# Per-slot semaphores and per-expert loads for the broadcast gate ring, with one packed-operand load moved in the sync engine's schedule

A Trainium2 kernel in raw Bass, reviewed for correctness before it was run.

## The reference

~~~python
import numpy as np
import jax
import jax.numpy as jnp
def _softmax(x, axis=-1):
    return jax.nn.softmax(x, axis=axis)
def _gelu(x):
    return jax.nn.gelu(x, approximate=True)
def _silu(x):
    return jax.nn.silu(x)
def _sigmoid(x):
    return jax.nn.sigmoid(x)
def _layernorm(x, axis=-1, eps=1e-05):
    m = jnp.mean(x, axis=axis, keepdims=True)
    v = jnp.var(x, axis=axis, keepdims=True)
    return (x - m) / jnp.sqrt(v + eps)
def _scatter_add(tgt, idx, src, axis=0):
    return tgt.at[idx].add(src)
def _segment_sum(src, seg, n):
    return jax.ops.segment_sum(src, seg, n)
kernel_name = 'mk_macaron_d1_jaxref_r8_dacf1b'
def setup_inputs(seed: int=0):
    np.random.seed(seed)
    _w = jnp.asarray
    def _L0_attn_setup():
        import jax, jax.numpy as jnp
        import numpy as np
        D_MODEL = 128
        NUM_HEADS = 16
        SEG = 64
        DIL = 4
        HEAD_DIM = D_MODEL // NUM_HEADS
        key = jax.random.key(seed)
        ks = jax.random.split(key, 5)
        B, S = (4, 512)
        sc = D_MODEL ** (-0.5)
        def w(k):
            return jax.random.normal(k, (D_MODEL, D_MODEL), jnp.float32) * sc
        z = jnp.zeros((D_MODEL,), jnp.float32)
        return {'x': jax.random.normal(ks[0], (B, S, D_MODEL), jnp.float32), 'Wq': w(ks[1]), 'bq': z, 'Wk': w(ks[2]), 'bk': z, 'Wv': w(ks[3]), 'bv': z, 'Wo': w(ks[4]), 'bo': z}
    _L0_attn_in = _L0_attn_setup()
    def _L0_ffn_setup():
        import jax, jax.numpy as jnp
        import numpy as np
        DIM, HEADS, EXPERTS, DFF = (128, 16, 8, 512)
        EPS = 1e-05
        def layernorm(x, g, b):
            mu = jnp.mean(x, -1, keepdims=True)
            var = jnp.mean(jnp.square(x - mu), -1, keepdims=True)
            return (x - mu) * jax.lax.rsqrt(var + EPS) * g + b
        key = jax.random.key(seed)
        ks = jax.random.split(key, 12)
        s = lambda d: 1.0 / np.sqrt(d)
        return {'x': jax.random.normal(ks[0], (2, 256, DIM), jnp.float32), 'conv_w': jax.random.normal(ks[1], (DIM, DIM, 3), jnp.float32) * s(DIM * 3), 'conv_b': jnp.zeros((DIM,), jnp.float32), 'wqkv': jax.random.normal(ks[2], (3 * DIM, DIM), jnp.float32) * s(DIM), 'bqkv': jnp.zeros((3 * DIM,), jnp.float32), 'wo': jax.random.normal(ks[3], (DIM, DIM), jnp.float32) * s(DIM), 'bo': jnp.zeros((DIM,), jnp.float32), 'ln1_g': jnp.ones((DIM,), jnp.float32), 'ln1_b': jnp.zeros((DIM,), jnp.float32), 'gate_w': jax.random.normal(ks[4], (DIM, EXPERTS), jnp.float32) * s(DIM), 'gate_b': jnp.zeros((EXPERTS,), jnp.float32), 'w1': jax.random.normal(ks[5], (EXPERTS, DIM, DFF), jnp.float32) * s(DIM), 'b1': jnp.zeros((EXPERTS, DFF), jnp.float32), 'w2': jax.random.normal(ks[6], (EXPERTS, DFF, DIM), jnp.float32) * s(DFF), 'b2': jnp.zeros((EXPERTS, DIM), jnp.float32), 'ln2_g': jnp.ones((DIM,), jnp.float32), 'ln2_b': jnp.zeros((DIM,), jnp.float32)}
    _L0_ffn_in = _L0_ffn_setup()
    _d = {'L0_attn_x': _L0_attn_in['x'], 'L0_attn_Wq': _L0_attn_in['Wq'], 'L0_attn_bq': _L0_attn_in['bq'], 'L0_attn_Wk': _L0_attn_in['Wk'], 'L0_attn_bk': _L0_attn_in['bk'], 'L0_attn_Wv': _L0_attn_in['Wv'], 'L0_attn_bv': _L0_attn_in['bv'], 'L0_attn_Wo': _L0_attn_in['Wo'], 'L0_attn_bo': _L0_attn_in['bo'], 'L0_ffn_conv_w': _L0_ffn_in['conv_w'], 'L0_ffn_conv_b': _L0_ffn_in['conv_b'], 'L0_ffn_wqkv': _L0_ffn_in['wqkv'], 'L0_ffn_bqkv': _L0_ffn_in['bqkv'], 'L0_ffn_wo': _L0_ffn_in['wo'], 'L0_ffn_bo': _L0_ffn_in['bo'], 'L0_ffn_ln1_g': _L0_ffn_in['ln1_g'], 'L0_ffn_ln1_b': _L0_ffn_in['ln1_b'], 'L0_ffn_gate_w': _L0_ffn_in['gate_w'], 'L0_ffn_gate_b': _L0_ffn_in['gate_b'], 'L0_ffn_w1': _L0_ffn_in['w1'], 'L0_ffn_b1': _L0_ffn_in['b1'], 'L0_ffn_w2': _L0_ffn_in['w2'], 'L0_ffn_b2': _L0_ffn_in['b2'], 'L0_ffn_ln2_g': _L0_ffn_in['ln2_g'], 'L0_ffn_ln2_b': _L0_ffn_in['ln2_b']}
    _x0 = _d['L0_attn_x']
    _d['L0_attn_x'] = jax.random.normal(jax.random.fold_in(jax.random.key(seed), 1), (8, 512, 128), dtype=_x0.dtype)
    del _x0
    return _d
def reference(L0_attn_x, L0_attn_Wq, L0_attn_bq, L0_attn_Wk, L0_attn_bk, L0_attn_Wv, L0_attn_bv, L0_attn_Wo, L0_attn_bo, L0_ffn_conv_w, L0_ffn_conv_b, L0_ffn_wqkv, L0_ffn_bqkv, L0_ffn_wo, L0_ffn_bo, L0_ffn_ln1_g, L0_ffn_ln1_b, L0_ffn_gate_w, L0_ffn_gate_b, L0_ffn_w1, L0_ffn_b1, L0_ffn_w2, L0_ffn_b2, L0_ffn_ln2_g, L0_ffn_ln2_b):
    def _L0_attn_ref(x, Wq, bq, Wk, bk, Wv, bv, Wo, bo):
        import jax, jax.numpy as jnp
        import numpy as np
        D_MODEL = 128
        NUM_HEADS = 16
        SEG = 64
        DIL = 4
        HEAD_DIM = D_MODEL // NUM_HEADS
        B, S, D = x.shape
        H, hd, seg, r = (NUM_HEADS, HEAD_DIM, SEG, DIL)
        scaling = hd ** (-0.5)
        Q = x @ Wq + bq
        K = x @ Wk + bk
        V = x @ Wv + bv
        pad = -S % seg
        if pad:
            Q = jnp.pad(Q, ((0, 0), (0, pad), (0, 0)))
            K = jnp.pad(K, ((0, 0), (0, pad), (0, 0)))
            V = jnp.pad(V, ((0, 0), (0, pad), (0, 0)))
        n = (S + pad) // seg
        sd = seg // r
        def split(t):
            return t.reshape(B, n, sd, r, H, hd)
        offs = jnp.arange(H) % r
        hidx = jnp.arange(H)
        Qs = split(Q)[:, :, :, offs, hidx, :]
        Ks = split(K)[:, :, :, offs, hidx, :]
        Vs = split(V)[:, :, :, offs, hidx, :]
        scores = jnp.einsum('bnshd,bnshd->bnsh', Qs, Ks) * scaling
        probs = jax.nn.softmax(scores, axis=2)
        attn = probs[..., None] * Vs
        out = jnp.zeros((B, n, sd, r, H, hd), x.dtype)
        out = out.at[:, :, :, offs, hidx, :].set(attn)
        out = out.reshape(B, n * seg, D)[:, :S]
        return out @ Wo + bo
    def _L0_ffn_ref(x, conv_w, conv_b, wqkv, bqkv, wo, bo, ln1_g, ln1_b, gate_w, gate_b, w1, b1, w2, b2, ln2_g, ln2_b):
        import jax, jax.numpy as jnp
        import numpy as np
        DIM, HEADS, EXPERTS, DFF = (128, 16, 8, 512)
        EPS = 1e-05
        def layernorm(x, g, b):
            mu = jnp.mean(x, -1, keepdims=True)
            var = jnp.mean(jnp.square(x - mu), -1, keepdims=True)
            return (x - mu) * jax.lax.rsqrt(var + EPS) * g + b
        B, S, D = x.shape
        H, dh = (HEADS, D // HEADS)
        xt = jnp.transpose(x, (0, 2, 1))
        xt = jax.lax.conv_general_dilated(xt, conv_w, (1,), [(1, 1)], dimension_numbers=('NCH', 'OIH', 'NCH'))
        x = jnp.transpose(xt + conv_b[None, :, None], (0, 2, 1))
        qkv = x @ wqkv.T + bqkv
        q, k, v = jnp.split(qkv, 3, axis=-1)
        q = q.reshape(B, S, H, dh).transpose(0, 2, 1, 3)
        k = k.reshape(B, S, H, dh).transpose(0, 2, 1, 3)
        v = v.reshape(B, S, H, dh).transpose(0, 2, 1, 3)
        scores = jnp.einsum('bhqd,bhkd->bhqk', q, k) / jnp.sqrt(jnp.float32(dh))
        attn = jax.nn.softmax(scores, axis=-1)
        ctx = jnp.einsum('bhqk,bhkd->bhqd', attn, v)
        ctx = ctx.transpose(0, 2, 1, 3).reshape(B, S, D)
        attn_out = ctx @ wo.T + bo
        x = layernorm(x + attn_out, ln1_g, ln1_b)
        probs = jax.nn.softmax(x @ gate_w + gate_b, axis=-1)
        h = jax.nn.relu(jnp.einsum('bsd,edf->bsef', x, w1) + b1)
        y = jnp.einsum('bsef,efd->bsed', h, w2) + b2
        moe_out = jnp.einsum('bse,bsed->bsd', probs, y)
        x = layernorm(x + moe_out, ln2_g, ln2_b)
        return x
    x = L0_attn_x
    x = x + 0.5 * _L0_ffn_ref(_layernorm(x, axis=-1), L0_ffn_conv_w, L0_ffn_conv_b, L0_ffn_wqkv, L0_ffn_bqkv, L0_ffn_wo, L0_ffn_bo, L0_ffn_ln1_g, L0_ffn_ln1_b, L0_ffn_gate_w, L0_ffn_gate_b, L0_ffn_w1, L0_ffn_b1, L0_ffn_w2, L0_ffn_b2, L0_ffn_ln2_g, L0_ffn_ln2_b)
    x = x + _L0_attn_ref(_layernorm(x, axis=-1), L0_attn_Wq, L0_attn_bq, L0_attn_Wk, L0_attn_bk, L0_attn_Wv, L0_attn_bv, L0_attn_Wo, L0_attn_bo)
    x = x + 0.5 * _L0_ffn_ref(_layernorm(x, axis=-1), L0_ffn_conv_w, L0_ffn_conv_b, L0_ffn_wqkv, L0_ffn_bqkv, L0_ffn_wo, L0_ffn_bo, L0_ffn_ln1_g, L0_ffn_ln1_b, L0_ffn_gate_w, L0_ffn_gate_b, L0_ffn_w1, L0_ffn_b1, L0_ffn_w2, L0_ffn_b2, L0_ffn_ln2_g, L0_ffn_ln2_b)
    return x
_drawn_inputs = setup_inputs
def setup_inputs(seed=0):
    import zlib
    import numpy as np
    out = dict(_drawn_inputs(seed))
    spreads = {'L0_attn_bq': (0.0, 2.0),
     'L0_attn_bk': (0.0, 0.8),
     'L0_attn_bv': (0.0, 0.8),
     'L0_attn_bo': (0.0, 0.1),
     'L0_ffn_conv_b': (0.0, 0.1),
     'L0_ffn_bqkv': (0.0, 0.1),
     'L0_ffn_bo': (0.0, 0.1),
     'L0_ffn_ln1_g': (1.0, 0.2),
     'L0_ffn_ln1_b': (0.0, 0.1),
     'L0_ffn_gate_b': (0.0, 0.417),
     'L0_ffn_b1': (0.0, 0.354),
     'L0_ffn_b2': (0.0, 0.269),
     'L0_ffn_ln2_g': (1.0, 0.2),
     'L0_ffn_ln2_b': (0.0, 0.1)}
    factors = {}
    for name, (base, spread) in spreads.items():
        noise = np.random.default_rng([zlib.crc32(name.encode()), seed]).standard_normal(out[name].shape)
        drawn = base * np.exp(spread * noise) if base else spread * noise
        out[name] = jnp.asarray(drawn.astype(out[name].dtype))
    for name, factor in factors.items():
        out[name] = (out[name] * factor).astype(out[name].dtype)
    return out
~~~

## The kernel before

This version passed the check below.

Parts that the change does not touch are left out, as marked.

~~~python
from contextlib import ExitStack
import numpy as np
import concourse.bass as bass
from concourse import mybir
ALU = mybir.AluOpType
ACT = mybir.ActivationFunctionType
AX = mybir.AxisListType
F32 = mybir.dt.float32
F32R = mybir.dt.float32r
BF16 = mybir.dt.bfloat16
B, S, D = 8, 512, 128
H, DH = 16, 8
E, FF = 8, 512
TC = S // 128
FC = FF // 128
G, HG = 4, 4
SEG, DIL = 64, 4
EPS = 1e-5
SCALE = float(DH) ** -0.5
UNITS = 2 * B
PART_OF_ROW = ((0, 0, 0, 1, 1, 2), (0, 1, 2, 0, 1, 0))
PAIRS = len(PART_OF_ROW[0])
RUNS_OF_PARTS = (((0, 3, 0, 0), (3, 2, 1, 0), (5, 1, 2, 1)), ((0, 3, 0, 1), (3, 2, 0, 1), (5, 1, 0, 1)))
PACK_LOADS = 16 * 6
SCORE_ROWS = 96
MAX_ROW = 96
TWO_ONES = float(np.array([0x3F803F80], np.uint32).view(np.float32)[0])
TICKS = 64
P2_AT = 24
PV_LAG = 5
EXPERTS_AT = 112
DOWN_LAG = 6
RING = 4
GATE_RING = 4
MID_FIRST = 6
class Unit:
    def __init__(self, number, parity):
        self.n, self.parity = number, parity
    def count(self, per_unit, k):
        return per_unit * self.n + k
def wait(eng, sem, value):
    if isinstance(value, int) and value <= 0:
        return
    eng.wait_ge(sem, value)
def macaron(nc, x, Wq, bq, Wk, bk, Wv, bv, Wo, bo, conv_w, conv_b, wqkv, bqkv, wo, bo2, ln1_g, ln1_b,
            gate_w, gate_b, w1, b1, w2, b2, ln2_g, ln2_b, out):
    with ExitStack() as ctx:
        def sb(name, shape, dt=F32):
            return ctx.enter_context(nc.sbuf_tensor(name, shape, dt))
        def psum(name):
            return ctx.enter_context(nc.psum_tensor(name, [128, 512], F32))
        def sem(name):
            return ctx.enter_context(nc.semaphore(name))
# ... lines 54 to 67 left out
        NV = E * FC + 8 + E
# ... lines 69 to 85 left out
        V = [sb(f"V{p}", [128, TC, H, DH + 1]) for p in range(2)]
# ... lines 87 to 93 left out
        x1h, x1l = sb("x1h", [128, S], F32R), sb("x1l", [128, S], F32R)
        lg, lg2, eg = sb("lg", [128, TC, E]), sb("lg2", [128, TC, E]), sb("eg", [128, TC, E])
        gmax, gsum, ginv = sb("gmax", [128, TC]), sb("gsum", [128, TC]), sb("ginv", [128, TC])
        gate = [sb(f"gate{p}", [128, TC, E]) for p in range(2)]
        gateT = sb("gateT", [E, S])
        hid = sb("hid", [128, 2, S])
        hidh, hidl = sb("hidh", [128, RING, S], F32R), sb("hidl", [128, RING, S], F32R)
        gate_b128 = sb("gate_b128", [128, GATE_RING, S])
        gated = sb("gated", [128, S])
        yacc = [sb(f"yacc{p}", [128, S]) for p in range(2)]
        zn = x1n
        m_xn = sb("m_xn", [128, S])
        mxh, mxl = xh[:, 1:S + 1], xl[:, 1:S + 1]
        mq = rest
        NSG = S // SEG
        mmax, msum, minv, mwt = (sb(n, [128, NSG, DIL]) for n in ("mmax", "msum", "minv", "mwt"))
        ln = {k: (sb(f"{k}_st", [128, TC, 6]), sb(f"{k}_mv", [128, TC, 2]), sb(f"{k}_ve", [128, TC]),
                  sb(f"{k}_rs", [128, TC])) for k in ("f", "c", "e", "m")}
        turned_vec, turned_conv, turned_qkv, turned_wo = score1[0], score1[1], score2[0], score2[1]
        stage = probs[:].rearrange("p a j q -> p (a j q)")
        conv_raw = stage[:, 0:3 * D].rearrange("p (i j) -> p i j", j=3)
        wqkv_raw = stage[:, 3 * D:6 * D].rearrange("p (j i) -> p j i", j=3)
        mws = stage[:, 6 * D:9 * D].rearrange("p (j i) -> p j i", j=3)
        wo_raw = stage[:, 9 * D:10 * D]
        vec_rows = stage[0:NV, 10 * D:11 * D]
        dram = [nc.dram_tensor(f"{n}_dram", [3, DH, H, S], BF16).ap() for n in ("q_parts", "k_parts")]
        stream = nc.dram_tensor("stream_dram", [B, S, D], F32).ap()
        gate_dram = nc.dram_tensor("gate_dram", [E, S], F32).ap()
        s = {}
        for n in """
            ld_x ld_vec ld_small ld_conv ld_qkv ld_wo ld_mid ld_bc
            zero_v k_zero pack_zero ident0 ident_ready held_dve held_sp consts pads_zero heads0 heads1 heads_ready mask_ready g2_half
            set_vT set_cols set_cT set_ch set_cl set_qT set_qh set_ql set_oT set_mh set_ml
            set_wh set_wl
            f_bn f_mv f_ve f_rs c_bn c_mv c_ve c_rs e_bn e_mv e_ve e_rs m_bn m_mv m_ve m_rs
            f_xn f_xT f_xh f_xl f_conv f_c f_ch f_cl f_qk f_p1 f_r1 f_p2 f_p3 f_v f_vs parts_out pack_in
            a_s1 a_max a_nmT a_m1 a_r1 a_m2 a_m3 a_m_in a_s2 a_exp a_pv a_ctx a_ctxT a_rden a_norm
            c_cT c_cTs c_x1 c_x1p c_xn c_xnT c_x1h c_x1f c_x1l gate_out gate_in
            c_gate f_in e_in e_stored m_in m_in2 m_stored c_lg c_gmax c_lg2 c_eg c_gsum c_ginv c_pr c_prT c_prTs
            h_mm h_hi h_full h_lo h_lo_alone y_mm y_gated y_acc
            e_T e_t e_zn e_zg e_zb e_x
            m_xn m_xT m_xh m_xl m_q m_mq m_k m_qk m_s m_max m_sc m_ex m_sum m_inv m_wt m_w m_v m_o m_out m_t
            m_x
        """.split():
            assert n not in s, n
            s[n] = sem(n)
        def col(k):
            return cols[:, k:k + 1]
        def chunk(ap, c):
            return ap[:, c * 128:(c + 1) * 128]
        def rows_of(dram, b):
            at = dram[b:b + 1] if isinstance(b, int) else dram[bass.ds(b, 1)]
            return at.rearrange("a (c p) d -> p (a c) d", p=128)
        def chunks(tile):
            return tile[:].rearrange("p (c d) -> p c d", c=TC)
        s["ld_w"] = [sem(f"ld_w{k}") for k in range(GATE_RING)]
        LAST_UNIT = UNITS - 1
        misc_uses = sorted(
            [(17 + 16 * g - TICKS * b, b, "a_m3r", 4, g + 1) for g, b in ((0, 0), (1, 0), (2, 0), (3, 1))]
            + [(44 + 16 * g - TICKS * b, b, "a_norm", 4, g + 1) for g, b in ((0, 0), (1, 0), (2, 1), (3, 1))]
            + [(32, 1, "c_cTs", 1, 1), (34, 1, "c_x1p", 1, 1), (46, 1, "c_x1h", 1, 1), (50, 1, "c_lg", 1, 1),
               (54, 1, "c_prTs", 1, 1), (55, 2, "e_t", 1, 1)]
            + [(26, -1, "f_xl", 1, 1), (36, -1, "f_cl", 1, 1), (38, -1, "f_r1", 2, 1), (41, -1, "f_r1", 2, 2),
               (57, -1, "f_vs", 1, 1)]
            + [(8, "mid", "m_xl", 1, 1), (11, "mid", "m_mq", 1, 1), (14, "mid", "m_qk", 1, 1),
               (20, "mid", "m_sc", 1, 1), (24, "mid", "m_o", 1, 1), (30, "mid", "m_t", 1, 1)],
            key=lambda use: use[0])
        assert len({use[0] for use in misc_uses}) == len(misc_uses)
        def in_iteration(i0, back):
            if back == "mid":
                return MID_FIRST <= i0 < MID_FIRST + B
            return 0 <= i0 - back <= LAST_UNIT
        def wait_misc(pe, tick, i, i0):
            before = [(t, b, n, per, k, 0) for t, b, n, per, k in misc_uses if t < tick]
            earlier = [(t, b, n, per, k, 1) for t, b, n, per, k in misc_uses]
            for t, b, n, per, k, ago in reversed(earlier + before):
                if in_iteration(i0 - ago, b):
                    u = i - ago - (MID_FIRST if b == "mid" else b)
                    name = "a_r1" if n == "a_m3r" else n
                    wait(pe, s[name], per * u + k)
                    return
        def run(eng, iteration):
            for i in (-1, 0, 1):
                iteration(i, i % 2, i)
            for a, b in ((2, MID_FIRST), (MID_FIRST, MID_FIRST + B)):
                with eng.Fori(a, b, 2) as r:
                    iteration(r, 0, a + 2)
                    iteration(r + 1, 1, a + 3)
            for i in (14, 15, 16, 17):
                iteration(i, i % 2, i)
        def walk(i, parity, i0, unit_tick, mid_tick=None):
            for t in range(TICKS):
                if mid_tick and in_iteration(i0, "mid"):
                    mid_tick(t, Unit(i - MID_FIRST, parity), i, i0)
                for back in (2, 1, 0, -1):
                    if in_iteration(i0, back):
                        unit_tick(t + TICKS * back, Unit(i - back, (parity - back) % 2), t, i, i0)
        def staged(k):
            return gate_b128[:, k % GATE_RING, :], s["ld_w"][k % GATE_RING], 16 * (k // GATE_RING + 1)
        def split_of(k):
            if k < E:
                return [w[:, k * FF:(k + 1) * FF] for w in (w1h, w1l)]
            return [w[:, (k - E) * FC:(k - E + 1) * FC, :].rearrange("p f d -> p (f d)") for w in (w2h, w2l)]
        FIRST_ALONE = (LAST_UNIT - 1) * E * FC + (2 * TICKS - EXPERTS_AT) // 2
        def alone(u, n):
            return isinstance(u.n, int) and u.n * E * FC + n >= FIRST_ALONE
        def hid_bank(u, n):
            return score1[0] if alone(u, n) and n % 2 else hid_ps
        def wait_lo(eng, u, k):
            if alone(u, k - 1):
                wait(eng, s["h_lo_alone"], u.n * E * FC + k - FIRST_ALONE)
            else:
                wait(eng, s["h_lo"], u.count(32, k))
        def end_block(eng, u):
            wait(eng, s["e_zn"], u.count(1, 1))
            wait(eng, s["g2_half"], 2)
            eng.tensor_tensor(chunks(zn), chunks(zn), g2_b[:].unsqueeze(1).to_broadcast([128, TC, D]), ALU.mult)\
                .then_inc(s["e_zg"], 1)
            wait(eng, s["e_zg"], u.count(1, 1))
            wait(eng, s["e_zb"], u.count(1, 1))
            eng.tensor_tensor(resid[:], resid[:], zn[:], ALU.add).then_inc(s["e_x"], 1)
        SPLIT_EVERY = TICKS // (2 * E)
        NM_AT = {17 + 16 * g: g for g in range(G)}
        CTX_AT = {44 + 16 * g: g for g in range(G)}
        LOADS_AT = ({-22: 0, -6: 1, 9: 2, 25: 3}, {-16: 0, -6: 1, 9: 2, 25: 3})
        block = ctx.enter_context(nc.Block())
        @block.sync
        def _(sp):
            def load(dst, src, name):
                sp.dma_start(dst, src).then_inc(s[name], 16)
            def row(v):
                return v.rearrange("(a n) -> a n", a=1)
            sp.dma_start(chunks(f_xn), rows_of(x, 0)).then_inc(s["f_in"], 16)
            load(conv_raw, conv_w, "ld_conv")
            load(wqkv_raw, wqkv.rearrange("(j o) i -> o j i", j=3), "ld_qkv")
            load(vec_rows[0:E * FC, :], b1.rearrange("e (f p) -> (e f) p", p=128), "ld_vec")
            load(vec_rows[V_CONV:V_CONV + 1, :], row(conv_b), "ld_vec")
            load(vec_rows[V_BQ:V_BQ + 2, :], bqkv[0:2 * D].rearrange("(a n) -> a n", a=2), "ld_vec")
            for k, v in ((V_G1, ln1_g), (V_B1, ln1_b), (V_MBQ, bq), (V_MBK, bk), (V_MBV, bv)):
                load(vec_rows[k:k + 1, :], row(v), "ld_vec")
            load(vec_rows[V_B2:V_B2 + E, :], b2, "ld_vec")
            load(wo_raw, wo, "ld_wo")
            for k, v in enumerate((Wq, Wk, Wv)):
                load(mws[:, k, :], v, "ld_mid")
            for dst, v in ((bv_b, bqkv[2 * D:3 * D]), (bo_b, bo2), (g2_b, ln2_g),
                           (b2_b, ln2_b), (mbo_b, bo)):
                load(dst[:], v.partition_broadcast(128), "ld_bc")
            load(gb_b[:], gate_b.partition_broadcast(128), "ld_bc")
            load(mwo[:], Wo, "ld_small")
            load(gws[:], gate_w, "ld_small")
            load(stream[B // 2:], x[B // 2:], "ld_x")
            def wait_sp(sem, value):
                wait(sp, sem, value)
                sp.sem_inc(s["held_sp"], 1)
            def tick(T, u, t, i, i0):
                for k, at in ((0, 40 - TICKS), (1, 43 - TICKS)):
                    if T == at:
                        wait_sp(s["pack_in"], u.count(PACK_LOADS * G, 0))
                        for part, written in enumerate(("f_p1", "f_p2", "f_p3")):
                            wait_sp(s[written], u.count(2, k + 1))
                            sp.dma_start(dram[k][part].rearrange("d h q -> h d q"), parts[k][:, part, :])\
                                .then_inc(s["parts_out"], 16)
                for k, (Tk, g) in [(k, at) for k in range(2) for at in LOADS_AT[k].items()]:
                    if T != Tk:
                        continue
                    wait_sp(s["parts_out"], u.count(96, 48 * (k + 1)))
                    wait_sp(s["a_s2"], (u.n - 1) * 64 + 16 * g + 16)
                    wait_sp(s["pack_zero"], 2)
                    wait_sp(s["pack_in"], u.count(PACK_LOADS * G, PACK_LOADS * g + PACK_LOADS // 2 * k))
                    hs = slice(g * HG, (g + 1) * HG)
                    for row, n, part, step in RUNS_OF_PARTS[k]:
                        src = dram[k][part:part + (n if step else 1), :, hs, :].rearrange("a d h q -> a d (h q)")
                        if not step:
                            src = src.to_broadcast([n, DH, HG * S])
                        sp.dma_start((Qp, Kp)[k][row * DH:(row + n) * DH, hs, :].rearrange("p h q -> p (h q)"), src)\
                            .then_inc(s["pack_in"], 16)
                if T - 2 in NM_AT:
                    g = NM_AT[T - 2]
                    wait_sp(s["a_m3"], u.count(4, g + 1))
                    wait_sp(s["pack_zero"], 2)
                    for part in range(3):
                        sp.dma_start(Qp[MAX_ROW + part:MAX_ROW + part + 1, g * HG:(g + 1) * HG, :],
                                     m_parts[:, part, :]).then_inc(s["a_m_in"], 16)
                if T == 119:
                    wait_sp(s["c_prTs"], u.count(1, 1))
                    wait_sp(s["gate_in"], u.count(32, 0))
                    sp.dma_start(gate_dram, gateT[:]).then_inc(s["gate_out"], 16)
                for half, at in ((0, 120), (1, 151)):
                    if T == at:
                        es = slice(half * GATE_RING, (half + 1) * GATE_RING)
                        wait_sp(s["gate_out"], u.count(16, 16))
                        wait_sp(s["y_gated"], u.count(8, half * GATE_RING))
                        if i0 < 2:
                            sp.wait_ge(s["set_wl"], 2 * E)
                        wait_sp(s["gate_in"], u.count(32, 16 * half))
                        sp.dma_start(gate_b128[:], gate_dram[es].partition_broadcast(128))\
                            .then_inc(s["gate_in"], 16)
                if T == 18 - TICKS and i0 >= 0:
                    wait_sp(s["f_xT"], u.count(1, 0))
                    if i0 < MID_FIRST:
                        sp.dma_start(chunks(f_xn), rows_of(x, u.n % B)).then_inc(s["f_in"], 16)
                    else:
                        sp.wait_ge(s["ld_x"], 16)
                        wait_sp(s["m_stored"], (u.n - (B - 2)) * 16)
                        sp.dma_start(chunks(f_xn), rows_of(stream, u.n % B)).then_inc(s["f_in"], 16)
                if T == 180:
                    wait_sp(s["e_stored"], u.count(16, 0))
                    if i0 > MID_FIRST:
                        wait_sp(s["m_stored"], ended_mids(i, i0) * 16 + 16)
                    src = rows_of(x, u.n % B) if i0 < MID_FIRST else rows_of(stream, u.n % B)
                    sp.dma_start(chunks(resid), src).then_inc(s["e_in"], 16)
                if T == 191:
                    wait_sp(s["e_x"], u.count(1, 1))
                    sp.dma_start(rows_of(out, u.n % B), chunks(resid)).then_inc(s["e_stored"], 16)
            def ended_mids(i, i0):
                return i - MID_FIRST + 1 if i0 < MID_FIRST + B else B
            def mid(t, b, i, i0):
                if t == 0:
                    wait_sp(s["e_stored"], (b.n + 1) * 16)
                    wait_sp(s["m_out"], b.count(1, 0))
                    sp.dma_start(chunks(m_xn), rows_of(out, b.n % B)).then_inc(s["m_in"], 16)
                if t == 20:
                    wait_sp(s["e_stored"], (i - 2) * 16)
                    sp.dma_start(chunks(resid), rows_of(out, b.n % B)).then_inc(s["m_in2"], 16)
                if t == 33:
                    wait_sp(s["m_x"], b.count(1, 1))
                    sp.dma_start(rows_of(stream, b.n % B), chunks(resid)).then_inc(s["m_stored"], 16)
            sp.sem_inc(s["m_stored"], 16)
            run(sp, lambda i, p, i0: walk(i, p, i0, tick, mid))
            sp.wait_ge(s["e_stored"], 16 * UNITS)
        @block.gpsimd
        def _(pool):
            pool.memset(ident[:], 0.0).then_inc(s["ident0"], 1)
            pool.wait_ge(s["ident0"], 1)
# ... lines 328 to 331 left out
            def load_expert(k):
                src = w1[k] if k < E else w2[k - E].rearrange("(f p) d -> p f d", p=128)
                dst, loaded, _ = staged(k)
                if k >= E:
                    dst = dst.rearrange("p (f d) -> p f d", f=FC)
                if k >= GATE_RING:
                    pool.wait_ge(s["set_wl"], k + 1 - GATE_RING)
                pool.dma_start(dst, src).then_inc(loaded, 16)
            def set_up():
                pool.memset(Kp[:].bitcast(F32), 0.0).then_inc(s["k_zero"], 1)
                pool.memset(Qp[:].bitcast(F32), 0.0).then_inc(s["pack_zero"], 1)
                for k in range(GATE_RING):
                    load_expert(k)
                pool.memset(heads8[:], 1.0).then_inc(s["heads0"], 1)
# ... lines 346 to 362 left out
            def tick(T, u, t, i, i0):
                if i0 == 0 and T == t and t % SPLIT_EVERY == 0:
                    k = t // SPLIT_EVERY
                    high, low = split_of(k)
                    pool.wait_ge(s["set_wh"], k + 1)
                    pool.tensor_tensor(low, staged(k)[0], high.bitcast(F32), ALU.subtract).then_inc(s["set_wl"], 1)
                if i0 == 0 and T == t and t % SPLIT_EVERY == 1 and t // SPLIT_EVERY + GATE_RING < 2 * E:
                    load_expert(t // SPLIT_EVERY + GATE_RING)
                if T == 22 - TICKS:
                    inv_std("f", u.n)
                    if i0 < 0:
                        set_up()
                for k, at in ((0, 39 - TICKS), (1, 42 - TICKS)):
                    if T == at:
                        wait(pool, s["f_p2"], u.count(2, k + 1))
                        pool.tensor_tensor(parts[k][:, 2, :], rest[:], parts[k][:, 1, :], ALU.subtract)\
                            .then_inc(s["f_p3"], 1)
                if T == 100:
                    inv_std("c", u.n)
                m = T - EXPERTS_AT - 1
                if 0 <= m < 64 and m % 2 == 0 and not alone(u, m // 2):
                    n = m // 2
                    wait(pool, s["h_hi"], u.count(32, n + 1))
                    wait(pool, s["y_mm"], u.count(32, n + 1 - RING))
                    pool.tensor_tensor(hidl[:, n % RING, :], hid[:, n % 2, :], hidh[:, n % RING, :].bitcast(F32),
                                       ALU.subtract).then_inc(s["h_lo"], 1)
                m = T - EXPERTS_AT - DOWN_LAG - 7
                if 0 <= m < 64 and m % 8 == 0:
                    e = m // 8
                    wait(pool, s["y_gated"], u.count(8, e + 1))
                    wait(pool, s["y_acc"], u.count(8, e))
                    ya = yacc[u.parity]
# ... lines 395 to 413 left out
        def _(act):
# ... lines 415 to 422 left out
            def tick(T, u, t, i, i0):
# ... lines 424 to 437 left out
                if T == 36 - TICKS:
                    wait(act, s["f_conv"], u.count(1, 1))
                    wait(act, s["f_qk"], u.count(2, 0))
                    act.activation(ch[:], misc[:], ACT.Identity, bias=col(V_CONV)).then_inc(s["f_ch"], 1)
                    wait(act, s["c_x1"], u.n - 1)
                    act.activation(conv[u.parity][:], misc[:], ACT.Identity, bias=col(V_CONV))\
                        .then_inc(s["f_c"], 1)
                for k, at, bias in ((0, 38 - TICKS, V_BQ), (1, 41 - TICKS, V_BK)):
                    if T == at:
                        wait(act, s["f_qk"], u.count(2, k + 1))
                        wait(act, s["parts_out"], u.count(96, 0))
                        act.activation(parts[k][:, 0, :], misc[:], ACT.Identity, bias=col(bias))\
                            .then_inc(s["f_p1"], 1)
                    if T == at + 1:
                        wait(act, s["f_r1"], u.count(2, k + 1))
                        act.activation(parts[k][:, 1, :], rest[:], ACT.Copy).then_inc(s["f_p2"], 1)
# ... lines 454 to 465 left out
                if T - 42 in (0, 16, 32, 48):
                    g = (T - 42) // 16
                    wait(act, s["a_pv"], u.count(16, 4 * g + 4))
                    wait(act, s["a_ctxT"], u.count(4, g))
                    wait(act, s["c_x1"], u.n)
                    act.activation(ctxT[:], ctx_ps[:], ACT.Copy).then_inc(s["a_ctx"], 1)
                if P2_AT <= T < P2_AT + 64:
# ... lines 473 to 477 left out
                if T == 96:
                    wait(act, s["c_cT"], u.count(1, 1))
                    act.activation(ctxT[:], misc[:], ACT.Copy).then_inc(s["c_cTs"], 1)
                if T == 110:
                    wait(act, s["c_x1f"], u.count(1, 1))
                    wait(act, s["h_mm"], u.count(32, 0))
                    act.activation(x1h[:], misc[:], ACT.Identity, bias=col(V_B1), scale=col(V_G1))\
                        .then_inc(s["c_x1h"], 1)
                if T == 115:
                    wait(act, s["c_lg2"], u.count(1, 1))
                    act.activation(eg[:], lg2[:], ACT.Exp).then_inc(s["c_eg"], 1)
                if T == 118:
                    wait(act, s["c_prT"], u.count(1, 1))
                    wait(act, s["gate_out"], u.count(16, 0))
                    act.activation(gateT[:], misc[0:E, :], ACT.Copy).then_inc(s["c_prTs"], 1)
                m = T - EXPERTS_AT
                if 0 <= m < 64 and m % 2 == 0:
                    n = m // 2
# ... lines 496 to 499 left out
                if T == 183:
                    wait(act, s["e_T"], u.count(1, 1))
                    if i0 < UNITS + 1:
                        wait(act, s["c_xnT"], u.n + 2)
                    act.activation(zn[:], misc[:], ACT.Copy).then_inc(s["e_t"], 1)
            def mid(t, b, i, i0):
# ... lines 506 to 522 left out
        def _(dve):
# ... lines 524 to 545 left out
                dve.tensor_tensor(mwl[:], mws, mwh[:].bitcast(F32), ALU.subtract).then_inc(s["set_ml"], 1)
                dve.wait_ge(s["heads_ready"], 1)
                dve.tensor_reduce(dil_mask[:], heads8[:].rearrange("p (a r d) -> p r a d", r=DIL, d=DH), AX.XY,
                                  ALU.max).then_inc(s["mask_ready"], 1)
                dve.wait_ge(s["ld_bc"], 16 * 6)
            def moments(key, n, src):
                st, mv, _, _ = ln[key]
                for c in range(TC):
                    last = dve.bn_stats(st[:, c, :], src(c))
                last.then_inc(s[f"{key}_bn"], 1)
                wait(dve, s[f"{key}_bn"], n + 1)
                dve.sem_inc(s["held_dve"], 1)
                for c in range(TC):
                    last = dve.bn_aggr(mv[:, c, :], st[:, c, :])
                last.then_inc(s[f"{key}_mv"], 1)
            def normalise(key, n, dst, src, done):
                _, mv, rs, _ = ln[key]
                wait(dve, s[f"{key}_rs"], n + 1)
                for c in range(TC):
                    last = dve.tensor_scalar(chunk(dst, c), src(c), mv[:, c, 0:1], rs[:, c:c + 1],
                                             ALU.subtract, ALU.mult)
                last.then_inc(s[done], 1)
            def tick(T, u, t, i, i0):
                m = T - EXPERTS_AT - 1
                if 0 <= m < 64 and m % 2 == 0:
                    n = m // 2
                    wait(dve, s["h_full"], u.count(32, n + 1))
                    wait(dve, s["y_mm"], u.count(32, n + 1 - RING))
                    dve.tensor_copy(hidh[:, n % RING, :], hid[:, n % 2, :]).then_inc(s["h_hi"], 1)
                    if alone(u, n):
                        wait(dve, s["h_hi"], u.count(32, n + 1))
                        dve.tensor_tensor(hidl[:, n % RING, :], hid[:, n % 2, :],
                                          hidh[:, n % RING, :].bitcast(F32), ALU.subtract).then_inc(s["h_lo_alone"], 1)
                m = T - EXPERTS_AT - DOWN_LAG - 6
                if 0 <= m < 64 and m % 8 == 0:
                    e = m // 8
                    wait(dve, s["y_mm"], u.count(32, 4 * e + 4))
                    wait(dve, s["gate_in"], u.count(32, 16 * (e // GATE_RING + 1)))
                    wait(dve, s["y_acc"], u.count(8, e))
                    dve.scalar_tensor_tensor(out=gated[:], in0=y_ps[:], scalar=col(V_B2 + e),
                                             in1=gate_b128[:, e % GATE_RING, :], op0=ALU.add, op1=ALU.mult)\
                        .then_inc(s["y_gated"], 1)
                if T == 184:
                    wait(dve, s["e_t"], u.count(1, 1))
                    moments("e", u.n, lambda c: chunk(zn, c))
                if T == 186:
                    normalise("e", u.n, zn, lambda c: chunk(zn, c), "e_zn")
                if T == 187 and i0 > LAST_UNIT + 1:
                    end_block(dve, u)
                if 0 <= T < 64:
                    h, qc = divmod(T, TC)
                    g = h // HG
                    wait(dve, s["a_s1"], u.count(64, T + 1))
                    if T % 16 == 0:
                        wait(dve, s["a_nmT"], u.count(4, g - 1))
                    dve.tensor_reduce(negmax[:, g % 2, T % 16:T % 16 + 1], score1[T % 2][:], AX.X, ALU.max,
                                      negate=True).then_inc(s["a_max"], 1)
                if T in NM_AT:
                    g = NM_AT[T]
                    wait(dve, s["a_m1"], u.count(4, g + 1))
                    dve.tensor_tensor(m_rest[:], misc[0:HG * TC, 0:128], m_parts[:, 0, :], ALU.subtract)\
                        .then_inc(s["a_r1"], 1)
                if T - 1 in NM_AT:
                    g = NM_AT[T - 1]
                    wait(dve, s["a_m2"], u.count(4, g + 1))
                    dve.tensor_tensor(m_parts[:, 2, :], m_rest[:], m_parts[:, 1, :], ALU.subtract)\
                        .then_inc(s["a_m3"], 1)
                if T in CTX_AT:
                    g = CTX_AT[T]
                    turned = misc[:].rearrange("p (c j r) -> p c j r", c=TC, j=HG)
                    wait(dve, s["a_ctxT"], u.count(4, g + 1))
                    wait(dve, s["c_cT"], u.count(1, 0))
                    dve.reciprocal(rden[:], turned[:, :, :, DH]).then_inc(s["a_rden"], 1)
                    wait(dve, s["a_rden"], u.count(4, g + 1))
                    dve.tensor_tensor(ctxs[:, :, g * HG:(g + 1) * HG, :], turned[:, :, :, 0:DH],
                                      rden[:].unsqueeze(3).to_broadcast([128, TC, HG, DH]), ALU.mult)\
                        .then_inc(s["a_norm"], 1)
                if T == 98:
                    wait(dve, s["c_x1"], u.count(1, 1))
                    wait(dve, s["e_x"], u.n - 1)
                    dve.tensor_tensor(x1n[:].rearrange("p (c d) -> p c d", c=TC),
                                      misc[:].rearrange("p (c d) -> p c d", c=TC),
                                      bo_b[:].unsqueeze(1).to_broadcast([128, TC, D]), ALU.add)\
                        .then_inc(s["c_x1p"], 1)
                if T == 99:
                    wait(dve, s["c_x1p"], u.count(1, 1))
                    moments("c", u.n, lambda c: chunk(x1n, c))
                if T == 102:
                    normalise("c", u.n, x1n, lambda c: chunk(x1n, c), "c_xn")
                if T == 110:
                    wait(dve, s["c_xnT"], u.count(1, 1))
                    wait(dve, s["e_T"], u.n - 1)
                    dve.tensor_scalar(yacc[u.parity][:], misc[:], col(V_G1), col(V_B1), ALU.mult, ALU.add)\
                        .then_inc(s["c_x1f"], 1)
                if T == 111:
                    wait(dve, s["c_x1h"], u.count(1, 1))
                    dve.tensor_tensor(x1l[:], yacc[u.parity][:], x1h[:].bitcast(F32), ALU.subtract)\
                        .then_inc(s["c_x1l"], 1)
                if T == 114:
                    wait(dve, s["c_gate"], u.count(1, 1))
# ... lines 646 to 672 left out
                if T == 36 - TICKS:
                    wait(dve, s["f_c"], u.count(1, 1))
                    dve.scalar_tensor_tensor(out=cl[:], in0=misc[:], scalar=col(V_CONV),
                                             in1=ch[:].bitcast(F32), op0=ALU.add, op1=ALU.subtract)\
                        .then_inc(s["f_cl"], 1)
                for k, at, bias in ((0, 38 - TICKS, V_BQ), (1, 41 - TICKS, V_BK)):
                    if T == at:
                        wait(dve, s["f_p1"], u.count(2, k + 1))
                        wait(dve, s["f_p3"], u.count(2, k))
# ... lines 682 to 743 left out
        def _(pe):
# ... lines 745 to 765 left out
            def tick(T, u, t, i, i0):
# ... lines 767 to 775 left out
                if T == 36 - TICKS:
# ... lines 777 to 781 left out
                    last.then_inc(s["f_conv"], 1)
                for k, at in ((0, 38 - TICKS), (1, 41 - TICKS)):
                    if T == at:
                        wait_misc(pe, t, i, i0)
                        wait(pe, s["f_cl"], u.count(1, 1))
# ... lines 787 to 807 left out
                if T == 96:
                    wait_misc(pe, t, i, i0)
                    wait(pe, s["a_norm"], u.count(4, 4))
                    for c in range(TC):
                        last = pe.transpose(chunk(misc, c), ctxs[:, c, :, :].rearrange("p h d -> p (h d)"), ident[:])
                    last.then_inc(s["c_cT"], 1)
                if T == 98:
                    wait_misc(pe, t, i, i0)
                    wait(pe, s["c_cTs"], u.count(1, 1))
                    for c in range(TC):
                        pe.matmul(chunk(misc, c), chunk(ctxT, c), woT[:], start=True, stop=False)
                        last = pe.matmul(chunk(misc, c), chunk(conv[p], c), ident[:], start=False, stop=True)
                    last.then_inc(s["c_x1"], 1)
                if T == 110:
                    wait_misc(pe, t, i, i0)
                    wait(pe, s["c_xn"], u.count(1, 1))
                    for c in range(TC):
                        last = pe.transpose(chunk(misc, c), chunk(x1n, c), ident[:])
                    last.then_inc(s["c_xnT"], 1)
                if T == 114:
                    wait_misc(pe, t, i, i0)
# ... lines 829 to 860 left out
                if 0 <= k < 64 and k % HG == 0:
# ... lines 862 to 872 left out
                    last.then_inc(s["a_pv"], 1)
                m = T - EXPERTS_AT
                if 0 <= m < 64 and m % 2 == 0:
                    n = m // 2
                    if n == 0:
                        wait(pe, s["c_x1h"], u.count(1, 1))
                    if i0 < 2:
                        wait(pe, s["set_wl"], E)
                    wait(pe, s["h_full"], u.count(32, n - 1 if alone(u, n - 1) else n))
                    w = slice(n * 128, (n + 1) * 128)
                    three(hid_bank(u, n)[:], w1h[:, w], w1l[:, w], x1h[:], x1l[:],
                          before_rlo=(s["c_x1l"], u.count(1, 1)) if n == 0 else None).then_inc(s["h_mm"], 1)
                m = T - EXPERTS_AT - DOWN_LAG
                if 0 <= m < 64 and m % 2 == 0:
                    n = m // 2
                    e, f = divmod(n, FC)
                    wait_lo(pe, u, n + 1)
                    if f == 0:
                        wait(pe, s["y_gated"], u.count(8, e))
                        if i0 < 2:
                            wait(pe, s["set_wl"], 2 * E)
                    three(y_ps[:], w2h[:, n, :], w2l[:, n, :], hidh[:, n % RING, :], hidl[:, n % RING, :],
                          start=(f == 0), stop=(f == FC - 1)).then_inc(s["y_mm"], 1)
            def mid(t, b, i, i0):
                if t == 8:
# ... lines 898 to 901 left out
                    last.then_inc(s["m_xT"], 1)
                for k, at, done in ((0, 11, "m_q"), (1, 14, "m_k"), (2, 24, "m_v")):
                    if t == at:
                        wait_misc(pe, t, i, i0)
                        wait(pe, s["m_xl"], b.count(1, 1))
# ... lines 907 to 918 left out
_INS = ["L0_attn_x", "L0_attn_Wq", "L0_attn_bq", "L0_attn_Wk", "L0_attn_bk", "L0_attn_Wv", "L0_attn_bv",
# ... lines 920 to 922 left out
def kernel(**inputs):
# ... lines 924 to 927 left out
    for name in _INS:
        a = np.ascontiguousarray(inputs[name])
        arrays[f"in_{name}"] = a
        args.append(nc.dram_tensor(f"in_{name}", a.shape, mybir.dt.from_np(a.dtype), kind="ExternalInput").ap())
    args.append(nc.dram_tensor("out", (B, S, D), F32, kind="ExternalOutput").ap())
# ... lines 933 to 935 left out
~~~

## The change

The gate rows used to reach `gate_b128` in two DMAs of four experts, so the second half waited until four experts had been gated. The change loads each expert's row with its own DMA into its own ring slot, counted on its own `gate_in[k]` semaphore, and refills a slot as soon as the vector engine has read it. The wait that protects `gate_dram` becomes a wait on `y_gated`. The first packed query load moves from tick -22 to -19, so the sync engine can issue the key parts' stores without first stopping for the query stores.

~~~diff
--- before.py
+++ after.py
@@ -127,9 +127,9 @@
             set_wh set_wl
             f_bn f_mv f_ve f_rs c_bn c_mv c_ve c_rs e_bn e_mv e_ve e_rs m_bn m_mv m_ve m_rs
             f_xn f_xT f_xh f_xl f_conv f_c f_ch f_cl f_qk f_p1 f_r1 f_p2 f_p3 f_v f_vs parts_out pack_in
             a_s1 a_max a_nmT a_m1 a_r1 a_m2 a_m3 a_m_in a_s2 a_exp a_pv a_ctx a_ctxT a_rden a_norm
-            c_cT c_cTs c_x1 c_x1p c_xn c_xnT c_x1h c_x1f c_x1l gate_out gate_in
+            c_cT c_cTs c_x1 c_x1p c_xn c_xnT c_x1h c_x1f c_x1l gate_out
             c_gate f_in e_in e_stored m_in m_in2 m_stored c_lg c_gmax c_lg2 c_eg c_gsum c_ginv c_pr c_prT c_prTs
             h_mm h_hi h_full h_lo h_lo_alone y_mm y_gated y_acc
             e_T e_t e_zn e_zg e_zb e_x
             m_xn m_xT m_xh m_xl m_q m_mq m_k m_qk m_s m_max m_sc m_ex m_sum m_inv m_wt m_w m_v m_o m_out m_t
@@ -145,8 +145,9 @@
             at = dram[b:b + 1] if isinstance(b, int) else dram[bass.ds(b, 1)]
             return at.rearrange("a (c p) d -> p (a c) d", p=128)
         def chunks(tile):
             return tile[:].rearrange("p (c d) -> p c d", c=TC)
+        s["gate_in"] = [sem(f"gate_in{k}") for k in range(GATE_RING)]
         s["ld_w"] = [sem(f"ld_w{k}") for k in range(GATE_RING)]
         LAST_UNIT = UNITS - 1
         misc_uses = sorted(
             [(17 + 16 * g - TICKS * b, b, "a_m3r", 4, g + 1) for g, b in ((0, 0), (1, 0), (2, 0), (3, 1))]
@@ -214,9 +215,9 @@
             eng.tensor_tensor(resid[:], resid[:], zn[:], ALU.add).then_inc(s["e_x"], 1)
         SPLIT_EVERY = TICKS // (2 * E)
         NM_AT = {17 + 16 * g: g for g in range(G)}
         CTX_AT = {44 + 16 * g: g for g in range(G)}
-        LOADS_AT = ({-22: 0, -6: 1, 9: 2, 25: 3}, {-16: 0, -6: 1, 9: 2, 25: 3})
+        LOADS_AT = ({-19: 0, -6: 1, 9: 2, 25: 3}, {-16: 0, -6: 1, 9: 2, 25: 3})
         block = ctx.enter_context(nc.Block())
         @block.sync
         def _(sp):
             def load(dst, src, name):
@@ -275,20 +276,21 @@
                         sp.dma_start(Qp[MAX_ROW + part:MAX_ROW + part + 1, g * HG:(g + 1) * HG, :],
                                      m_parts[:, part, :]).then_inc(s["a_m_in"], 16)
                 if T == 119:
                     wait_sp(s["c_prTs"], u.count(1, 1))
-                    wait_sp(s["gate_in"], u.count(32, 0))
+                    wait_sp(s["y_gated"], u.count(8, 0))
                     sp.dma_start(gate_dram, gateT[:]).then_inc(s["gate_out"], 16)
-                for half, at in ((0, 120), (1, 151)):
+                for e, at in [(e, 120) for e in range(GATE_RING)] + [(e, EXPERTS_AT + DOWN_LAG + 7 + 8 * (e - GATE_RING))
+                                                                     for e in range(GATE_RING, E)]:
                     if T == at:
-                        es = slice(half * GATE_RING, (half + 1) * GATE_RING)
-                        wait_sp(s["gate_out"], u.count(16, 16))
-                        wait_sp(s["y_gated"], u.count(8, half * GATE_RING))
-                        if i0 < 2:
-                            sp.wait_ge(s["set_wl"], 2 * E)
-                        wait_sp(s["gate_in"], u.count(32, 16 * half))
-                        sp.dma_start(gate_b128[:], gate_dram[es].partition_broadcast(128))\
-                            .then_inc(s["gate_in"], 16)
+                        if e == 0:
+                            wait_sp(s["gate_out"], u.count(16, 16))
+                            if i0 < 2:
+                                sp.wait_ge(s["set_wl"], 2 * E)
+                        if e >= GATE_RING:
+                            wait_sp(s["y_gated"], u.count(8, e - GATE_RING + 1))
+                        sp.dma_start(gate_b128[:, e % GATE_RING, :], gate_dram[e].partition_broadcast(128))\
+                            .then_inc(s["gate_in"][e % GATE_RING], 16)
                 if T == 18 - TICKS and i0 >= 0:
                     wait_sp(s["f_xT"], u.count(1, 0))
                     if i0 < MID_FIRST:
                         sp.dma_start(chunks(f_xn), rows_of(x, u.n % B)).then_inc(s["f_in"], 16)
@@ -579,9 +581,9 @@
                 m = T - EXPERTS_AT - DOWN_LAG - 6
                 if 0 <= m < 64 and m % 8 == 0:
                     e = m // 8
                     wait(dve, s["y_mm"], u.count(32, 4 * e + 4))
-                    wait(dve, s["gate_in"], u.count(32, 16 * (e // GATE_RING + 1)))
+                    wait(dve, s["gate_in"][e % GATE_RING], u.count(32, 16 * (e // GATE_RING + 1)))
                     wait(dve, s["y_acc"], u.count(8, e))
                     dve.scalar_tensor_tensor(out=gated[:], in0=y_ps[:], scalar=col(V_B2 + e),
                                              in1=gate_b128[:, e % GATE_RING, :], op0=ALU.add, op1=ALU.mult)\
                         .then_inc(s["y_gated"], 1)
~~~

## The check

The check is the build for the chip, then a run in the instruction-level simulator with its race detector on. The run must end, and the outputs must be finite and agree with the reference within bounds. The ways it can end:

A. it passes
B. a data race: two accesses to the same memory (SBUF, PSUM or DRAM) that nothing orders, a PSUM bank conflict among them
C. a semaphore race: a wait that different increments can meet, or an increment or clear that is not ordered with a wait and can change what the wait sees
D. deadlock or hang: instructions wait on each other for ever, whether the build finds the cycle, the simulator stops, or the run times out
E. NaN or inf turns up in an output or on the way
F. wrong values: finite, but they differ from the reference by more than the check allows
G. a read of memory that was never written or still holds another tile's data, or an access out of bounds
H. the build refuses the kernel: no space, an operand or instruction that the hardware rules do not allow, or a check of the builder such as low-precision accumulation
I. the chip stops the program with an error

## The review, before the run

**Gate ring refill.** Slot `e % 4` is written by SP and read by DVE at T = 124 + 8e. The loads of e = 4..7 stand at T = 125, 133, 141 and 149, each behind `wait_sp(s["y_gated"], u.count(8, e - GATE_RING + 1))`, so the slot's reader has finished. The loads of e = 0..3 at T = 120 follow the T = 119 wait for `y_gated >= 8u`, which covers the previous unit's e = 4..7. Safe.

**Gate counts.** Each `gate_in[k]` receives two increments of 16 per unit. DVE waits for 32u + 16, then 32u + 32. The second DMA is issued only after DVE has passed the first wait, so one DMA at a time is in flight per semaphore. Safe.

**`gate_dram` rewrite.** The old wait on `gate_in` is gone. `y_gated >= 8u` implies that DVE waited for all eight row loads, so their DRAM reads are done. The `gate_out` wait at e == 0 precedes all four loads. Safe.

**Setup staging in `gate_b128`.** `set_wl >= 2 * E` is still awaited at e == 0 when `i0 < 2`, and unit 0 reaches T = 120 at i0 = 1. Safe.

**Deadlock.** SP now stops at t = 61, 5, 13 and 21 for DVE work of t = 60, 4, 12 and 20. The pack, `a_m_in` and `e_in` DMAs those ticks need stand earlier in SP's order. No cycle found.

**Shapes and resources.** `gate_dram[e]` is [512] and broadcasts to [128, 512], matching `gate_b128[:, e % GATE_RING, :]`. Three more semaphores bring the visible count to about 152. No arithmetic changes.

**`LOADS_AT`, the least trustworthy place.** The stores of the split parts stand at `((0, 40 - TICKS), (1, 43 - TICKS))`, which is T = -24 for q and T = -21 for k. Each is three DMAs of +16 on the same `parts_out`. The q load for g = 0 waits `wait_sp(s["parts_out"], u.count(96, 48 * (k + 1)))`, which is 96u + 48.

At T = -22 this wait stood between the two groups of stores. Only the three q stores could bring the count to 96u + 48, and the k stores were issued after it passed.

At T = -19 SP has already issued the k stores. Six DMAs, worth 96, may be in flight when SP waits for 48. Two q stores and one k store meet it as well as three q stores do. The Trainium skill's page "DMA: Bandwidth & Descriptors" says DMAs of one issuing engine need not complete in order, and that such a shared count can be filled by the later DMA.

Other orderings were sought:
- The k stores wait for `f_p1`, `f_p2`, `f_p3` of k = 1. ACT's write of `parts[1]` waits only for `parts_out >= 96u`, which is the previous unit.
- The `rest` buffer chains through `f_p3`, not through the q stores' completion.
- The other waits at the load (`a_s2`, `pack_zero`, `pack_in`) concern earlier units or setup.
- No other SP work at t = 43..45 waits on `parts_out`.

So the load of `dram[0]` into `Qp` is not ordered after all q stores. It happens first for unit 0 at i = -1, where the wait is for 48 with up to 96 outstanding. The loads at -6, 9 and 25 are safe, because the k load at -16 waits for the full 96u + 96.

The detector should object to the ambiguous wait even if simulated timing lets q finish first. The alternative report is a DRAM race between the q store and the q load.

A 8%, B 9%, C 79%, D 1%, E 0.5%, F 1%, G 0.5%, H 1%, I 0%.

Forecast: C

## The result

The version failed with a semaphore race.

~~~text
SemaphoreRace: SP (I-99) waits for semaphore $166 parts_out >= 48, which can be met by SP (I-81) (incremented it to 16), SP (I-84) (incremented it to 32), SP (I-87) (incremented it to 48) and also by SP (I-91) (incremented it to 64), SP (I-94) (incremented it to 80), SP (I-97) (incremented it to 96): on hardware the wait may pass after either.
~~~

## The repair

A later version passed the same check. Against the failing version:

~~~diff
--- before.py
+++ after.py
@@ -120,19 +120,19 @@
         stream = nc.dram_tensor("stream_dram", [B, S, D], F32).ap()
         gate_dram = nc.dram_tensor("gate_dram", [E, S], F32).ap()
         s = {}
         for n in """
             ld_x ld_vec ld_small ld_conv ld_qkv ld_wo ld_mid ld_bc
             zero_v k_zero pack_zero ident0 ident_ready held_dve held_sp consts pads_zero heads0 heads1 heads_ready mask_ready g2_half
             set_vT set_cols set_cT set_ch set_cl set_qT set_qh set_ql set_oT set_mh set_ml
             set_wh set_wl
             f_bn f_mv f_ve f_rs c_bn c_mv c_ve c_rs e_bn e_mv e_ve e_rs m_bn m_mv m_ve m_rs
-            f_xn f_xT f_xh f_xl f_conv f_c f_ch f_cl f_qk f_p1 f_r1 f_p2 f_p3 f_v f_vs parts_out pack_in
+            f_xn f_xT f_xh f_xl f_conv f_c f_ch f_cl f_qk f_p1 f_r1 f_p2 f_p3 f_v f_vs pack_in
             a_s1 a_max a_nmT a_m1 a_r1 a_m2 a_m3 a_m_in a_s2 a_exp a_pv a_ctx a_ctxT a_rden a_norm
             c_cT c_cTs c_x1 c_x1p c_xn c_xnT c_x1h c_x1f c_x1l gate_out
             c_gate f_in e_in e_stored m_in m_in2 m_stored c_lg c_gmax c_lg2 c_eg c_gsum c_ginv c_pr c_prT c_prTs
             h_mm h_hi h_full h_lo h_lo_alone y_mm y_gated y_acc
             e_T e_t e_zn e_zg e_zb e_x
             m_xn m_xT m_xh m_xl m_q m_mq m_k m_qk m_s m_max m_sc m_ex m_sum m_inv m_wt m_w m_v m_o m_out m_t
             m_x
         """.split():
             assert n not in s, n
@@ -140,18 +140,19 @@
         def col(k):
             return cols[:, k:k + 1]
         def chunk(ap, c):
             return ap[:, c * 128:(c + 1) * 128]
         def rows_of(dram, b):
             at = dram[b:b + 1] if isinstance(b, int) else dram[bass.ds(b, 1)]
             return at.rearrange("a (c p) d -> p (a c) d", p=128)
         def chunks(tile):
             return tile[:].rearrange("p (c d) -> p c d", c=TC)
+        s["parts_out"] = [sem("q_parts_out"), sem("k_parts_out")]
         s["gate_in"] = [sem(f"gate_in{k}") for k in range(GATE_RING)]
         s["ld_w"] = [sem(f"ld_w{k}") for k in range(GATE_RING)]
         LAST_UNIT = UNITS - 1
         misc_uses = sorted(
             [(17 + 16 * g - TICKS * b, b, "a_m3r", 4, g + 1) for g, b in ((0, 0), (1, 0), (2, 0), (3, 1))]
             + [(44 + 16 * g - TICKS * b, b, "a_norm", 4, g + 1) for g, b in ((0, 0), (1, 0), (2, 1), (3, 1))]
             + [(32, 1, "c_cTs", 1, 1), (34, 1, "c_x1p", 1, 1), (46, 1, "c_x1h", 1, 1), (50, 1, "c_lg", 1, 1),
                (54, 1, "c_prTs", 1, 1), (55, 2, "e_t", 1, 1)]
             + [(26, -1, "f_xl", 1, 1), (36, -1, "f_cl", 1, 1), (38, -1, "f_r1", 2, 1), (41, -1, "f_r1", 2, 2),
@@ -247,23 +248,23 @@
                 wait(sp, sem, value)
                 sp.sem_inc(s["held_sp"], 1)
             def tick(T, u, t, i, i0):
                 for k, at in ((0, 40 - TICKS), (1, 43 - TICKS)):
                     if T == at:
                         wait_sp(s["pack_in"], u.count(PACK_LOADS * G, 0))
                         for part, written in enumerate(("f_p1", "f_p2", "f_p3")):
                             wait_sp(s[written], u.count(2, k + 1))
                             sp.dma_start(dram[k][part].rearrange("d h q -> h d q"), parts[k][:, part, :])\
-                                .then_inc(s["parts_out"], 16)
+                                .then_inc(s["parts_out"][k], 16)
                 for k, (Tk, g) in [(k, at) for k in range(2) for at in LOADS_AT[k].items()]:
                     if T != Tk:
                         continue
-                    wait_sp(s["parts_out"], u.count(96, 48 * (k + 1)))
+                    wait_sp(s["parts_out"][k], u.count(48, 48))
                     wait_sp(s["a_s2"], (u.n - 1) * 64 + 16 * g + 16)
                     wait_sp(s["pack_zero"], 2)
                     wait_sp(s["pack_in"], u.count(PACK_LOADS * G, PACK_LOADS * g + PACK_LOADS // 2 * k))
                     hs = slice(g * HG, (g + 1) * HG)
                     for row, n, part, step in RUNS_OF_PARTS[k]:
                         src = dram[k][part:part + (n if step else 1), :, hs, :].rearrange("a d h q -> a d (h q)")
                         if not step:
                             src = src.to_broadcast([n, DH, HG * S])
                         sp.dma_start((Qp, Kp)[k][row * DH:(row + n) * DH, hs, :].rearrange("p h q -> p (h q)"), src)\
@@ -441,19 +442,19 @@
                     wait(act, s["f_conv"], u.count(1, 1))
                     wait(act, s["f_qk"], u.count(2, 0))
                     act.activation(ch[:], misc[:], ACT.Identity, bias=col(V_CONV)).then_inc(s["f_ch"], 1)
                     wait(act, s["c_x1"], u.n - 1)
                     act.activation(conv[u.parity][:], misc[:], ACT.Identity, bias=col(V_CONV))\
                         .then_inc(s["f_c"], 1)
                 for k, at, bias in ((0, 38 - TICKS, V_BQ), (1, 41 - TICKS, V_BK)):
                     if T == at:
                         wait(act, s["f_qk"], u.count(2, k + 1))
-                        wait(act, s["parts_out"], u.count(96, 0))
+                        wait(act, s["parts_out"][k], u.count(48, 0))
                         act.activation(parts[k][:, 0, :], misc[:], ACT.Identity, bias=col(bias))\
                             .then_inc(s["f_p1"], 1)
                     if T == at + 1:
                         wait(act, s["f_r1"], u.count(2, k + 1))
                         act.activation(parts[k][:, 1, :], rest[:], ACT.Copy).then_inc(s["f_p2"], 1)
                         if i0 < 0 and k == 1:
                             act.wait_ge(s["ld_mid"], 48)
                             act.activation(mwh[:], mws, ACT.Copy).then_inc(s["set_mh"], 1)
                 if T in NM_AT:
~~~

## Which parts matter

Each of these was run through the same check:

- the repair without its part at lines 129 to 129 (from `f_xn f_xT f_xh f_xl f_conv f_c f_ch f_cl f_qk f_p1 f_r1 f_p2 f_p3 f_v `) of the failing version: passed the check

## Why

The fault comes from moving the first entry of `LOADS_AT` from -22 to -19. The stores of the split parts did not move. They stand at `((0, 40 - TICKS), (1, 43 - TICKS))`, which is T = -24 for q and T = -21 for k. Both groups make three DMAs that add 16 each to the single semaphore `parts_out`.

The q load for g = 0 begins with `wait_sp(s["parts_out"], u.count(96, 48 * (k + 1)))`, which is 96u + 48 for k = 0.

In the passing version SP ran q stores at -24, this wait at -22, then k stores at -21. When SP waited, only the three q stores were outstanding, so 96u + 48 could mean nothing else. The wait also held the k stores back.

In the failing version SP runs q stores at -24, k stores at -21, then the wait at -19. Six DMAs, worth 96, may be outstanding while SP asks for 48. Any mix worth 48 passes, for example two q stores and one k store, and nothing else holds the q load until `dram[0]` is written.

The message fits unit 0, because `parts_out` gains 96 per unit and only there does it rise from 0 to 96. I-81, I-84 and I-87 are the three q stores (16, 32, 48). I-91, I-94 and I-97 are the three k stores (64, 80, 96). The spacing agrees: each later part costs a wait, a `held_sp` increment and a DMA. The gap of four before I-91 holds one more `held_sp` increment, since the `pack_in` wait for 0 emits no wait of its own. The values are those of the simulated run, and the detector objects because either group could have met the wait.

The repair gives each operand its own semaphore through these lines:
- `s["parts_out"] = [sem("q_parts_out"), sem("k_parts_out")]`
- `.then_inc(s["parts_out"][k], 16)`
- `wait_sp(s["parts_out"][k], u.count(48, 48))`

Now 48u + 48 on the q semaphore can be reached only when all three q stores of that unit have landed. The next unit's q stores stand at this unit's T = 40, after its last q load at T = 25, so they cannot fill the count either. This cures the ordering and does not merely silence the check. It also keeps the load at -19, so the k stores still go out without stopping for the q stores.

ACT's line `wait(act, s["parts_out"][k], u.count(48, 0))` follows from the split, since the name now holds a list and each semaphore gains 48 per unit. It keeps the old guard on rewriting `parts[k]`. The repair without that line was not run.

Removing `parts_out` from the name string does not matter: the repair without that part passed. The list is assigned afterwards and replaces the entry, so the string would only allocate an unused semaphore.

The `gate_in` split, the per-expert loads and the `y_gated` wait before `gate_dram` have nothing to do with the failure. The repair leaves them as they were, and that version passed.

Putting the load back at -22 and keeping the gate change should also remove the race (not run). The message does not settle whether the simulated q load read `dram[0]` too early, or whether a DRAM race would have been reported next.

## On a chip

It could do harm on a chip: the Trainium skill's page "DMA: Bandwidth & Descriptors" says DMAs of one issuing engine need not complete in order and reports stale data on trn2 when two in-flight DMAs shared one semaphore. Here the q load could copy parts of `dram[0]` that a q store had not yet written, giving wrong query operands and so wrong attention scores. How often the timing would allow it is not shown.

## The review in hindsight

The forecast was right in letter and in place. The deciding step was to set the moved tick beside ticks that had not moved. The review noted that at T = -22 the wait "stood between the two groups of stores", and that at T = -19 "SP has already issued the k stores". It then put numbers on it: a wait for 48 with up to 96 outstanding, first in unit 0. The message shows the same threshold and the same six increments.

It also looked for another ordering that could make the count unambiguous, through `f_p1` to `f_p3`, `rest` and the other waits at the load, and found none. That separates a real ambiguity from a suspicious one.

It did not let the larger part of the diff, the gate ring, draw the forecast. It closed that part with counts per slot, and the repaired version, which keeps the gate code unchanged, passed.

It left 9% for a data race on `dram[0]`, the same missing order seen as a memory access. The result reports the semaphore race and says nothing about the other.

## What to carry to other kernels

When a wait is moved in an engine's program, list every increment of its semaphore, from any engine, that nothing orders after the new position, not only those the wait is meant for. A threshold below the total outstanding is ambiguous once DMAs of a second group, issued with nothing to order them after the first group's completion, are in flight on the same semaphore, because DMAs of one queue need not complete in order. Either issue the second group only after the wait for the first, or give each group that is waited for separately its own semaphore and rescale every other wait on the old one.
